# Redistribution of the shifted-difference subtractions between VectorE and GpSimd in the attention stage

A Trainium2 kernel in raw Bass, reviewed for correctness before it was run.

## The reference

~~~python
import numpy as np
import jax
import jax.numpy as jnp
def _softmax(x, axis=-1):
    return jax.nn.softmax(x, axis=axis)
def _gelu(x):
    return jax.nn.gelu(x, approximate=True)
def _silu(x):
    return jax.nn.silu(x)
def _sigmoid(x):
    return jax.nn.sigmoid(x)
def _layernorm(x, axis=-1, eps=1e-05):
    m = jnp.mean(x, axis=axis, keepdims=True)
    v = jnp.var(x, axis=axis, keepdims=True)
    return (x - m) / jnp.sqrt(v + eps)
def _scatter_add(tgt, idx, src, axis=0):
    return tgt.at[idx].add(src)
def _segment_sum(src, seg, n):
    return jax.ops.segment_sum(src, seg, n)
kernel_name = 'mk_conv_seq_d2_conv_nchw32_r4_3a845d'
def setup_inputs(seed: int=0):
    np.random.seed(seed)
    _w = jnp.asarray
    def _rec_inputs():
        import jax
        import jax.numpy as jnp
        _gk = jax.random.key(seed)
        x = 7.22e-05 + 1 * jax.random.normal(jax.random.fold_in(_gk, 1), (16, 32, 32, 32), jnp.float32)
        return x
    x = _rec_inputs()
    def _L0_conv_setup():
        import jax, jax.numpy as jnp
        import numpy as np
        B, C, H, W = (16, 32, 32, 32)
        K = 8
        HP, WP = (H // K, W // K)
        P = HP * WP
        key = jax.random.key(seed)
        k1, k2 = jax.random.split(key)
        x = jax.random.normal(k1, (B, C, H, W), dtype=jnp.float32)
        g_weight = jax.random.normal(k2, (C * P, C * P), dtype=jnp.float32) * (1.0 / np.sqrt(C * P))
        return {'x': x, 'g_weight': g_weight}
    _L0_conv_all = _L0_conv_setup()
    _L0_conv_in = {k: v for k, v in _L0_conv_all.items() if k in ('g_weight',)}
    del _L0_conv_all
    def _L1_conv_setup():
        import jax, jax.numpy as jnp
        import numpy as np
        from jax import lax
        SHIFTS = (1, 3)
        DN = ('NCHW', 'OIHW', 'NCHW')
        def _diff_kernels(C):
            w1 = np.array([[[-1, 0, 0], [0, 1, 0], [0, 0, 0]], [[0, -1, 0], [0, 1, 0], [0, 0, 0]], [[0, 0, -1], [0, 1, 0], [0, 0, 0]], [[0, 0, 0], [-1, 1, 0], [0, 0, 0]]], dtype=np.float32)
            w1 = w1.reshape(4, 1, 3, 3)
            w2 = w1[:, :, ::-1, ::-1].copy()
            k1 = jnp.asarray(np.tile(w1, (C, 1, 1, 1)))
            k2 = jnp.asarray(np.tile(w2, (C, 1, 1, 1)))
            return (k1, k2)
        def _dwconv(x, w, dilation, groups):
            return lax.conv_general_dilated(x, w, window_strides=(1, 1), padding='SAME', rhs_dilation=(dilation, dilation), feature_group_count=groups, dimension_numbers=DN)
        def _spatial_attention(cen):
            B, C, H, W = cen.shape
            k1, k2 = _diff_kernels(C)
            outs = []
            for shift in SHIFTS:
                o1 = _dwconv(cen, k1, shift, C)
                o2 = _dwconv(cen, k2, shift, C)
                prod = (o1 * o2).reshape(B, C, 4, H, W)
                outs.append(jnp.min(prod, axis=2))
            out = jnp.stack(outs, axis=-1)
            return jnp.max(out, axis=-1) + jnp.mean(out, axis=-1)
        key = jax.random.key(seed)
        k1, k2, k3 = jax.random.split(key, 3)
        B, C, H, W = (8, 32, 64, 64)
        cen = jax.random.normal(k1, (B, C, H, W), dtype=jnp.float32)
        mask = jnp.ones((B, 1, H, W), dtype=jnp.float32)
        dw_weight = jax.random.normal(k2, (C, 1, 3, 3), dtype=jnp.float32) * 0.1
        pw_weight = jax.random.normal(k3, (C, C, 1, 1), dtype=jnp.float32) * 0.1
        return {'cen': cen, 'mask': mask, 'dw_weight': dw_weight, 'pw_weight': pw_weight}
    _L1_conv_all = _L1_conv_setup()
    _L1_conv_in = {k: v for k, v in _L1_conv_all.items() if k in ('mask', 'dw_weight', 'pw_weight')}
    del _L1_conv_all
    return {'x': x, 'L0_conv_g_weight': _L0_conv_in['g_weight'], 'L1_conv_mask': _L1_conv_in['mask'], 'L1_conv_dw_weight': _L1_conv_in['dw_weight'], 'L1_conv_pw_weight': _L1_conv_in['pw_weight']}
def reference(x, L0_conv_g_weight, L1_conv_mask, L1_conv_dw_weight, L1_conv_pw_weight):
    import jax
    import jax.numpy as jnp
    def _L0_conv_ref(x, g_weight):
        import jax, jax.numpy as jnp
        import numpy as np
        B, C, H, W = (16, 32, 32, 32)
        K = 8
        HP, WP = (H // K, W // K)
        P = HP * WP
        n, c, Hh, Ww = x.shape
        k = K
        hp, wp = (Hh // k, Ww // k)
        p = hp * wp
        residual = x
        xp = x.reshape(n, c, hp, k, wp, k).transpose(0, 1, 2, 4, 3, 5)
        xf = xp.reshape(n, c * p, k, k)
        out = jnp.einsum('oi,nikj->nokj', g_weight, xf)
        out = out.reshape(n, c, hp, wp, k, k).transpose(0, 1, 2, 4, 3, 5).reshape(n, c, Hh, Ww)
        return out + residual
    def _L1_conv_ref(cen, mask, dw_weight, pw_weight):
        import jax, jax.numpy as jnp
        import numpy as np
        from jax import lax
        SHIFTS = (1, 3)
        DN = ('NCHW', 'OIHW', 'NCHW')
        def _diff_kernels(C):
            w1 = np.array([[[-1, 0, 0], [0, 1, 0], [0, 0, 0]], [[0, -1, 0], [0, 1, 0], [0, 0, 0]], [[0, 0, -1], [0, 1, 0], [0, 0, 0]], [[0, 0, 0], [-1, 1, 0], [0, 0, 0]]], dtype=np.float32)
            w1 = w1.reshape(4, 1, 3, 3)
            w2 = w1[:, :, ::-1, ::-1].copy()
            k1 = jnp.asarray(np.tile(w1, (C, 1, 1, 1)))
            k2 = jnp.asarray(np.tile(w2, (C, 1, 1, 1)))
            return (k1, k2)
        def _dwconv(x, w, dilation, groups):
            return lax.conv_general_dilated(x, w, window_strides=(1, 1), padding='SAME', rhs_dilation=(dilation, dilation), feature_group_count=groups, dimension_numbers=DN)
        def _spatial_attention(cen):
            B, C, H, W = cen.shape
            k1, k2 = _diff_kernels(C)
            outs = []
            for shift in SHIFTS:
                o1 = _dwconv(cen, k1, shift, C)
                o2 = _dwconv(cen, k2, shift, C)
                prod = (o1 * o2).reshape(B, C, 4, H, W)
                outs.append(jnp.min(prod, axis=2))
            out = jnp.stack(outs, axis=-1)
            return jnp.max(out, axis=-1) + jnp.mean(out, axis=-1)
        C = cen.shape[1]
        out = lax.stop_gradient(_spatial_attention(cen))
        g = _dwconv(out, dw_weight, 1, C)
        g = lax.conv_general_dilated(g, pw_weight, (1, 1), 'SAME', dimension_numbers=DN)
        out_mask = jax.nn.sigmoid(g)
        return cen * out_mask + cen
    def _gn(v, G=16, eps=1e-05):
        B_, C_, H_, W_ = v.shape
        g = v.reshape(B_, G, C_ // G, H_, W_)
        m = jnp.mean(g, axis=(2, 3, 4), keepdims=True)
        s = jnp.var(g, axis=(2, 3, 4), keepdims=True)
        return ((g - m) / jnp.sqrt(s + eps)).reshape(v.shape)
    def _ln_c(v, eps=1e-06):
        m = jnp.mean(v, axis=1, keepdims=True)
        s = jnp.var(v, axis=1, keepdims=True)
        return (v - m) / jnp.sqrt(s + eps)
    def _ln_t(v, eps=1e-05):
        m = jnp.mean(v, axis=-1, keepdims=True)
        s = jnp.var(v, axis=-1, keepdims=True)
        return (v - m) / jnp.sqrt(s + eps)
    def _to_tokens(v):
        B_, C_, H_, W_ = v.shape
        return v.reshape(B_, C_, H_ * W_).transpose(0, 2, 1)
    def _from_tokens(t, like):
        B_, C_, H_, W_ = like.shape
        return t.transpose(0, 2, 1).reshape(B_, C_, H_, W_)
    x = _L0_conv_ref(x, L0_conv_g_weight)
    x = _L1_conv_ref(x, L1_conv_mask, L1_conv_dw_weight, L1_conv_pw_weight)
    return x
_drawn_inputs = setup_inputs
def setup_inputs(seed=0):
    import zlib
    import numpy as np
    out = dict(_drawn_inputs(seed))
    spreads = {}
    factors = {}
    for name, (base, spread) in spreads.items():
        noise = np.random.default_rng([zlib.crc32(name.encode()), seed]).standard_normal(out[name].shape)
        drawn = base * np.exp(spread * noise) if base else spread * noise
        out[name] = jnp.asarray(drawn.astype(out[name].dtype))
    for name, factor in factors.items():
        out[name] = (out[name] * factor).astype(out[name].dtype)
    return out
~~~

## The kernel before

This version passed the check below.

~~~python
import concourse.bass as bass
from concourse import mybir
from contextlib import ExitStack
def build(nc, first, x, g_weight, taps, out):
    f32 = mybir.dt.float32
    ALU = mybir.AluOpType
    ACT = mybir.ActivationFunctionType
    N, C, H, W = 16, 32, 32, 32
    QUADS = 4
    P = QUADS * C
    G = N // QUADS
    HALF = G // 2
    K = 8
    HP, WP = H // K, W // K
    BANK = 512
    PAD = 3
    CW = W + 2 * PAD
    AW = W + 2
    TAPS = 3
    SHIFTS = (1, 3)
    DIRS = ((1, 1), (1, 0), (1, -1), (0, 1))
    ND = len(DIRS)
    PLANES = [(s * dy, s * dx) for s in SHIFTS for dy, dx in DIRS]
    NP = len(PLANES)
    SLOT_BANKS = 6
    SUM_BANK = 2
    SMALL = (0, 1, 2, 3, 4, 5, 0, 1)
    SMALL_NEXT = (2, 3, 4, 5, 0, 1, 2, 3)
    WIDE = (0, 2, 4, 0, 2, 2, 0, 4)
    WIDE_AFTER_SUM = (0, 0, 2, 4, 0, 2, 0, 4)
    SMALL_AFTER_SUM = (0, 1, 0, 1, 2, 3, 4, 5)
    SLOT_BANK = (SMALL, SMALL_NEXT, WIDE, WIDE_AFTER_SUM, WIDE_AFTER_SUM, SMALL_AFTER_SUM)
    S_ROWS = [(max(0, K * h - PAD), min(H, K * (h + 1) - PAD)) for h in [0] + list(range(HP + 1))]
    T = len(S_ROWS)
    S_IMGS = [(0, G // 2), (G // 2, G)] + [(0, G)] * (T - 2)
    PIECES = [(h, g0, g1, w) for h in range(HP) for g0, g1 in (S_IMGS[:2] if h == 0 else [(0, G)])
              for w in range(0, WP, 2)]
    CEN_FOR = [min(len(PIECES), 2 * (t + 1)) for t in range(T)]
    SR = BANK // (G * W)
    LAST = H // SR - 1
    V_ROWS = [(SR * s, SR * (s + 1)) for s in range(LAST)] + [(SR * LAST, H - SR // 2), (H - SR // 2, H)]
    STRIPS = len(V_ROWS)
    AFTER = [min(t for t in range(T) if S_IMGS[t][1] == G and S_ROWS[t][1] >= min(H, r1 + 1)) for _, r1 in V_ROWS]
    AFTER_ROW = [min(H, r1 + 1) for _, r1 in V_ROWS]
    UNITS = [(0,), (1, 2), (3, 4), (5,), (6,), (7,), (8,)]
    UNIT_OF = [i for i, strips in enumerate(UNITS) for _ in strips]
    STAGE_OF = [0, 1, 2, 0, 3, 4, 5]
    N_STAGES = 3
    DVE_SUBTRACTS = [(0, 0), (0, 4), (1, 4)]
    PE_SUBTRACTS = [(3, 5), (4, 5), (4, 1), (5, 1), (5, 5)]
    MOVE_AFTER = {(0, 2): 2, (0, 4): 3, (1, 0): 4, (1, 3): 5, (1, 6): 6, (2, 0): 7, (2, 2): 8, (2, 4): 9}
    DIFFERENCES_AFTER = {(2, 6): [0], (2, 7): [1], (3, 6): [2], (4, 4): [3, 4]}
    DIFFERENCES_BEFORE_STRIP = {1: [2], 3: [3, 4]}
    GATE_AFTER = {(3, 4): 0, (4, 1): 1, (4, 7): 2}
    KEEP_AFTER = {3: 0, 4: 0, 5: 1}
    POOL_UNITS = 3
    RESULT_AFTER = [(4, 1), (4, 6), (5, NP - 1)]
    OWN_AFTER = {(0, 3): (1, 2), (0, NP - 1): (2, HP)}
    PE_SUMS = range(2, T - 1)
    SUM_BEFORE_STRIP = {0: 2, 3: 3, 5: 4}
    STORE_AFTER = {2: 0, 4: 1, 6: 2}
    N_WINDOWS = 3
    WARM_BEFORE_X = 2
    WARM_BEFORE_SUM = {}
    WARM_BEFORE_STRIP = {3: 1, 5: 5}
    ACT_WINDOWS = {(5, 2): [(5, 2), (5, 3)], (5, 5): [(6, 2), (6, 3)]}
    with ExitStack() as ctx:
        def sb(name, shape):
            return ctx.enter_context(nc.sbuf_tensor(name, shape, f32))
        def sem(name):
            return ctx.enter_context(nc.semaphore(name))
        IN_WINDOW = QUADS * SR * G * AW
        stage_at = max(N_WINDOWS * IN_WINDOW, N * K * W + WP * HP * WP * C)
        early = sb("early", [P, stage_at + (N_STAGES - 1) * G * K * W])
        W_BAND = WP * WP * C
        X_HALF = QUADS * WP * HALF * K * K
        CHUNK = WP * C + QUADS * HALF * K * K
        x_at = WP * CHUNK
        w_at = x_at + X_HALF
        chunk = [early[:, k * CHUNK:(k + 1) * CHUNK] for k in range(WP)]
        chunk_w = [c[:, 0:WP * C].rearrange("p (m c) -> p m c", m=WP) for c in chunk]
        chunk_x = [c[:, WP * C:CHUNK].rearrange("p (q f) -> p q f", q=QUADS) for c in chunk]
        x_rest = early[:, x_at:w_at].rearrange("p (w q f) -> p w q f", q=QUADS, w=WP)
        w_rest = early[:, w_at:w_at + (HP - 1) * W_BAND].rearrange("p (h m k c) -> p h m k c", h=HP - 1, m=WP, k=WP)
        w_rest_diag = early[:, w_at:w_at + (HP - 1) * W_BAND].rearrange("p (h f) -> p h f", h=HP - 1)
        window = [early[:, i * IN_WINDOW:(i + 1) * IN_WINDOW].rearrange("p (q f) -> p q f", q=QUADS)
                  for i in range(N_WINDOWS)]
        stage_places = [stage_at, 2 * IN_WINDOW, stage_at + G * K * W]
        stage = [early[:, at:at + G * K * W] for at in stage_places]
        stage += [early[:, i * BANK:(i + 1) * BANK] for i in range(max(STAGE_OF) + 1 - N_STAGES)]
        cen = sb("cen", [P, H + 2 * PAD, G, CW])
        att = sb("att", [P, H + 2, G, AW])
        u = [sb(f"u{j}", [P, (H if dy else K) + dy, G, W + abs(dx)]) for j, (dy, dx) in enumerate(PLANES)]
        m1 = [sb(f"m1_{i}", [P, G * K * W]) for i in range(2)]
        m3 = sb("m3", [P, G * K * W])
        eye = sb("eye", [P, BANK + P])
        minus = sb("minus", [P, P])
        warm_sigmoid = sb("warm_sigmoid", [P, 1])
        own = sb("own", [P, HP, C])
        taps_sb = sb("taps_sb", [P, 2, TAPS + C])
        wc = sb("wc", [P, 2, TAPS, C])
        slots = ctx.enter_context(nc.psum_tensor("slots", [P, SLOT_BANKS * BANK], f32))
        acc = ctx.enter_context(nc.psum_tensor("acc", [P, 2 * BANK], f32))
        chunk_loaded = [sem(f"chunk_loaded_{k}") for k in range(WP)]
        x_loaded = sem("x_loaded")
        w_loaded = sem("w_loaded")
        taps_loaded = sem("taps_loaded")
        window_loaded = [sem("window_loaded_0"), sem("window_loaded_1")]
        last_window_dve = sem("last_window_dve")
        last_window_act = sem("last_window_act")
        part_copied = sem("part_copied")
        windows_padded = sem("windows_padded")
        stored = [sem(f"stored_{i}") for i in range(len(stage))]
        eye_zeroed = sem("eye_zeroed")
        eye_ready = sem("eye_ready")
        cen_padded = sem("cen_padded")
        att_padded = sem("att_padded")
        own_zeroed = sem("own_zeroed")
        own_ready = sem("own_ready")
        minus_zeroed = sem("minus_zeroed")
        minus_ready = sem("minus_ready")
        chunk_ready = sem("chunk_ready")
        w_ready = sem("w_ready")
        subtracted = sem("subtracted")
        u_moved = sem("u_moved")
        wc_ready = sem("wc_ready")
        mixed = sem("mixed")
        cen_ready = sem("cen_ready")
        u_ready = sem("u_ready")
        u_ready_dve = sem("u_ready_dve")
        u_copied = sem("u_copied")
        multiplied = sem("multiplied")
        compared = sem("compared")
        summed = sem("summed")
        least = sem("least")
        m3_kept = sem("m3_kept")
        weighed = sem("weighed")
        att_ready = sem("att_ready")
        convolved = sem("convolved")
        sigmoid_ready = sem("sigmoid_ready")
        gate_ready = sem("gate_ready")
        gated_pool = sem("gated_pool")
        gated = sem("gated")
        def pixels(t):
            return (S_IMGS[t][1] - S_IMGS[t][0]) * (S_ROWS[t][1] - S_ROWS[t][0]) * W
        def u_new(j, t):
            dy = PLANES[j][0]
            r0, r1 = S_ROWS[t]
            return (r0 + (dy if r0 else 0), r1 + dy)
        def u_rows(j, r0, r1, col, t):
            base = 0 if PLANES[j][0] else S_ROWS[t][0]
            return u[j][:, r0 - base:r1 - base, slice(*S_IMGS[t]), col:col + W]
        def subtract(eng, j, t):
            dy, dx = PLANES[j]
            r0, r1 = u_new(j, t)
            g = slice(*S_IMGS[t])
            left, wide = PAD + min(0, dx), W + abs(dx)
            base = 0 if dy else S_ROWS[t][0]
            return eng.tensor_tensor(
                u[j][:, r0 - base:r1 - base, g],
                cen[:, PAD + r0:PAD + r1, g, left:left + wide],
                cen[:, PAD + r0 - dy:PAD + r1 - dy, g, left - dx:left - dx + wide], ALU.subtract)
        def here(j, t):
            return u_rows(j, *S_ROWS[t], max(0, -PLANES[j][1]), t)
        def ahead(j, t):
            dy, dx = PLANES[j]
            r0, r1 = S_ROWS[t]
            return u_rows(j, r0 + dy, r1 + dy, max(0, dx), t)
        def packed(ap, t):
            return ap[:, 0:pixels(t)].rearrange("p (y g x) -> p y g x", g=S_IMGS[t][1] - S_IMGS[t][0], x=W)
        def slot(j, t):
            at = SLOT_BANK[t][j] * BANK
            return slots[:, at:at + pixels(t)]
        def slot_px(j, t):
            return packed(slot(j, t), t)
        def n_compared(j, t):
            return NP * t - 2 * t + (ND - 1) * (j // ND) + j % ND
        def n_att(t):
            return t + 1 + len([i for i in PE_SUMS if i <= t])
        def n_att_strip(s):
            t = AFTER[s]
            first_half = t in PE_SUMS and AFTER_ROW[s] <= S_ROWS[t][0] + SR
            return n_att(t) - (1 if first_half else 0)
        def half_rows(t, b):
            r0 = S_ROWS[t][0] + SR * b
            return att[:, 1 + r0:1 + r0 + SR, :, 1:1 + W]
        def banks_of(j, t):
            return range(SLOT_BANK[t][j], SLOT_BANK[t][j] - (-pixels(t) // BANK))
        def wait_freed(eng, j, t):
            if j == "sum":
                eng.wait_ge(att_ready, n_att(t))
            elif j == NP - 1 and t in PE_SUMS:
                eng.wait_ge(least, t - PE_SUMS[0] + 1)
            elif j == NP - 1:
                eng.wait_ge(att_ready, n_att(t))
            elif j % ND == 0:
                eng.wait_ge(multiplied, NP * t + j + 1)
            else:
                eng.wait_ge(compared, n_compared(j, t))
        def wait_slot(eng, j, t):
            held = {}
            for t0 in range(max(0, t - 1), t + 1):
                for j0 in range(NP if t0 < t else j):
                    for bank in banks_of(j0, t0):
                        held[bank] = (j0, t0)
                if t0 < t and t0 in PE_SUMS:
                    held[SUM_BANK] = held[SUM_BANK + 1] = ("sum", t0)
            for j0, t0 in dict.fromkeys(held[bank] for bank in banks_of(j, t) if bank in held):
                wait_freed(eng, j0, t0)
        def x_images(k, q, g0):
            if g0:
                return x_rest[:, k, q]
            at = chunk_x[k][:, q]
            return bass.AP(tensor=at.tensor, offset=at.offset,
                           ap=[list(at.ap[0]), [x_rest[:, k, q].offset - at.offset, G // HALF], [1, HALF * K * K]])
        def difference_px(i):
            t, j = PE_SUBTRACTS[i]
            r0, r1 = u_new(j, t)
            at = BANK * (i % 2) if r1 - r0 <= SR else 0
            return acc[:, at:at + (r1 - r0) * G * W]
        def first_mixed(w):
            n = HALF * K * K
            return acc[:, w * BANK:w * BANK + n] if w < 2 else slots[:, (w + 2) * BANK:(w + 2) * BANK + n]
        def mixed_px(g0, g1, w):
            if g1 == HALF:
                return first_mixed(w).rearrange("p (g y x) -> p g y x", g=HALF, x=K)
            at = w * G * K * K
            return acc[:, at + g0 * K * K:at + g1 * K * K].rearrange("p (g y x) -> p g y x", g=g1 - g0, x=K)
        def cen_px(h, g0, g1, w):
            return cen[:, PAD + K * h:PAD + K * (h + 1), g0:g1, PAD + K * w:PAD + K * (w + 1)].rearrange(
                "p y g x -> p g y x")
        def att_px(t):
            r0, r1 = S_ROWS[t]
            return att[:, 1 + r0:1 + r1, slice(*S_IMGS[t]), 1:1 + W]
        def conv_bank(s):
            n = G * (V_ROWS[s][1] - V_ROWS[s][0]) * W
            if s >= LAST:
                return slots[:, BANK * (s - LAST):BANK * (s - LAST) + n]
            return acc[:, (s + 1) % 2 * BANK:((s + 1) % 2 + 1) * BANK]
        def unit_conv(i):
            return acc[:] if len(UNITS[i]) == 2 else conv_bank(UNITS[i][0])
        def unit_px(ap):
            return ap.rearrange("p (y g x) -> p y g x", g=G, x=W)
        def unit_rows(i):
            return V_ROWS[UNITS[i][0]][0], V_ROWS[UNITS[i][-1]][1]
        def staged(i):
            r0, r1 = unit_rows(i)
            return unit_px(stage[STAGE_OF[i]][:, 0:G * (r1 - r0) * W])
        def cen_rows(i):
            r0, r1 = unit_rows(i)
            return cen[:, PAD + r0:PAD + r1, :, PAD:PAD + W]
        def result(eng, i):
            eng.wait_ge(gate_ready, i + 1)
            return eng.tensor_tensor(staged(i), staged(i), cen_rows(i), ALU.mult)
        EARLY_PARTS = [(q, dy, *rows) for q in range(QUADS) for dy, rows in enumerate(((0, 2), (0, 1), (3, 4)))]
        PARTS_OF = {LAST: [(q, 2, 0, 2) for q in range(QUADS)] + [(q, 1, 1, 2) for q in range(QUADS)],
                    LAST + 1: [(q, dy, 2, 4) for dy in range(2) for q in range(QUADS)]
                              + [(q, 2, 2, 3) for q in range(QUADS)]}
        DVE_PARTS, ACT_PARTS, POOL_PARTS = ({LAST: PARTS_OF[LAST][a:b], LAST + 1: PARTS_OF[LAST + 1][c:d]}
                                            for a, b, c, d in ((0, 4, 0, 5), (4, 7, 5, 9), (7, 8, 9, 12)))
        def last_part(q, dy, a, b):
            first = SR * LAST + dy
            return (window[2][C * dy:C * (dy + 1), q, G * AW * a:G * AW * b],
                    att[C * q:C * (q + 1), first + a:first + b].rearrange("p y g x -> p (y g x)"))
        def window_source(s, q):
            first = att[C * q:C * (q + 1), SR * s:SR * (s + 1)].rearrange("p y g x -> p (y g x)")
            return bass.AP(tensor=first.tensor, offset=first.offset,
                           ap=[list(first.ap[0]), [G * AW, TAPS], list(first.ap[1])])
        ACT_ISSUES = [part for parts in ACT_WINDOWS.values() for part in parts]
        block = ctx.enter_context(nc.Block())
        @block.sync
        def _(sp):
            for k in (0, 2):
                sp.dma_start(chunk[k], first[:, k * CHUNK:(k + 1) * CHUNK]).then_inc(chunk_loaded[k], 16)
            sp.dma_start(taps_sb[:].rearrange("p a f -> p (a f)"), taps[:, :]).then_inc(taps_loaded, 16)
            sp.wait_ge(chunk_loaded[0], 16)
            sp.dma_start(early[:, x_at:w_at], x[:, :]).then_inc(x_loaded, 16)
            sp.dma_start(early[:, w_at:w_at + (HP - 1) * W_BAND], g_weight[:, :]).then_inc(w_loaded, 16)
            def store(i):
                r0, r1 = unit_rows(i)
                if i < POOL_UNITS:
                    sp.wait_ge(gated_pool, i + 1)
                else:
                    sp.wait_ge(gated, i - POOL_UNITS + 1)
                sp.dma_start(out[:, G * r0 * W:G * r1 * W],
                             stage[STAGE_OF[i]][:, 0:G * (r1 - r0) * W]).then_inc(stored[STAGE_OF[i]], 16)
            sp.wait_ge(att_padded, 1)
            sp.wait_ge(mixed, len(PIECES))
            n = N_WINDOWS * IN_WINDOW
            r = -(-n // ((WP - 1) * P))
            sp.dma_start(early[TAPS * C:P, 0:n].rearrange("p (r f) -> p r f", r=r),
                         eye[TAPS * C:P, 0:n // r].rearrange("p (r f) -> p r f", r=1).to_broadcast(
                             [P - TAPS * C, r, n // r])).then_inc(windows_padded, 16)
            for s in range(LAST):
                sp.wait_ge(att_ready, n_att_strip(s))
                if s >= 2:
                    sp.wait_ge(convolved, s - 1)
                for q in range(QUADS):
                    if (s, q) not in ACT_ISSUES:
                        sp.dma_start(window[s % 2][0:TAPS * C, q], window_source(s, q)
                                     ).then_inc(window_loaded[s % 2], 16)
                if s in STORE_AFTER:
                    store(STORE_AFTER[s])
            for i in range(len(STORE_AFTER), len(UNITS)):
                store(i)
            for k in range(len(stage)):
                sp.wait_ge(stored[k], 16 * STAGE_OF.count(k))
        @block.gpsimd
        def _(pool):
            nc.gpsimd.memset(eye[:, 0:BANK], 0.0).then_inc(eye_zeroed, 1)
            mid = eye[:, BANK:BANK + P]
            nc.gpsimd.memset(mid, 0.0).then_inc(eye_zeroed, 1)
            pool.wait_ge(eye_zeroed, 2)
            nc.gpsimd.affine_select(out=mid, in_=mid, compare_op=ALU.not_equal, fill=1.0, base=0,
                                    pattern=[[-1, P]], channel_multiplier=1).then_inc(eye_ready, 1)
            nc.gpsimd.memset(own[:], 0.0).then_inc(own_zeroed, 1)
            pool.wait_ge(own_zeroed, 1)
            nc.gpsimd.affine_select(out=own[:], in_=own[:], compare_op=ALU.not_equal, fill=1.0, base=0,
                                    pattern=[[-1, HP], [-HP, C]], channel_multiplier=1).then_inc(own_ready, 1)
            nc.gpsimd.memset(minus[:], 0.0).then_inc(minus_zeroed, 1)
            pool.wait_ge(minus_zeroed, 1)
            nc.gpsimd.affine_select(out=minus[:], in_=minus[:], compare_op=ALU.not_equal, fill=-1.0, base=0,
                                    pattern=[[-1, P]], channel_multiplier=1).then_inc(minus_ready, 1)
            for edge in (att[:, 0], att[:, H + 1], att[:, 1:H + 1, :, 0], att[:, 1:H + 1, :, W + 1]):
                last = nc.gpsimd.memset(edge, 0.0)
            last.then_inc(att_padded, 1)
            def add_own(h0, h1):
                at = w_rest_diag[:, h0 - 1:h1 - 1]
                diag = bass.AP(tensor=at.tensor, offset=at.offset,
                               ap=[list(at.ap[0]), [W_BAND, h1 - h0], [(WP + 1) * C, WP], [1, C]])
                pool.wait_ge(w_loaded, 16)
                return nc.gpsimd.tensor_tensor(
                    diag, diag, own[:, h0:h1].rearrange("p h (r c) -> p h r c", r=1).to_broadcast(
                        [P, h1 - h0, WP, C]), ALU.add)
            pool.wait_ge(cen_padded, 1)
            for t in range(T):
                pool.wait_ge(cen_ready, CEN_FOR[t])
                if t == 0:
                    pool.wait_ge(u_ready_dve, 1)
                for j in range(NP):
                    if (t, j) not in DVE_SUBTRACTS + PE_SUBTRACTS:
                        if PLANES[j][0] == 0 and t >= 1:
                            pool.wait_ge(multiplied, NP * (t - 1) + j + 1)
                        subtract(nc.gpsimd, j, t).then_inc(u_ready, 1)
                    if (t, j) in RESULT_AFTER:
                        result(pool, RESULT_AFTER.index((t, j))).then_inc(gated_pool, 1)
                    if (t, j) in OWN_AFTER:
                        add_own(*OWN_AFTER[t, j]).then_inc(w_ready, 1)
            pool.wait_ge(att_ready, n_att(T - 2))
            pool.wait_ge(stored[1], 16)
            pool.wait_ge(u_ready, NP * T - len(DVE_SUBTRACTS) - len(PE_SUBTRACTS))
            pool.wait_ge(gated_pool, POOL_UNITS)
            for n, part in enumerate(EARLY_PARTS):
                if n:
                    pool.wait_ge(part_copied, n)
                nc.gpsimd.tensor_copy(*last_part(*part)).then_inc(part_copied, 1)
            pool.wait_ge(att_ready, n_att(T - 1))
            for n, part in enumerate(POOL_PARTS[LAST] + POOL_PARTS[LAST + 1]):
                pool.wait_ge(part_copied, len(EARLY_PARTS) + n)
                nc.gpsimd.tensor_copy(*last_part(*part)).then_inc(part_copied, 1)
        @block.scalar
        def _(act):
            for k in (1, 3):
                act.dma_start(chunk[k], first[:, k * CHUNK:(k + 1) * CHUNK]).then_inc(chunk_loaded[k], 16)
            act.wait_ge(eye_zeroed, 1)
            nc.scalar.activation(warm_sigmoid[:], eye[:, 0:1], ACT.Sigmoid)
            def move_mixed(i):
                h, g0, g1, w0 = PIECES[i]
                if i == 0:
                    act.wait_ge(cen_padded, 1)
                act.wait_ge(mixed, i + 1)
                for w in (w0, w0 + 1):
                    last = nc.scalar.activation(cen_px(h, g0, g1, w), mixed_px(g0, g1, w), ACT.Copy)
                last.then_inc(cen_ready, 1)
            def copy_ahead(j, t):
                n_dve = len([p for p in DVE_SUBTRACTS if p <= (t, j)])
                if (t, j) in DVE_SUBTRACTS:
                    act.wait_ge(u_ready_dve, n_dve)
                elif (t, j) in PE_SUBTRACTS:
                    act.wait_ge(u_moved, PE_SUBTRACTS.index((t, j)) + 1)
                else:
                    n_pe = len([p for p in PE_SUBTRACTS if p <= (t, j)])
                    act.wait_ge(u_ready, NP * t + j + 1 - n_dve - n_pe)
                wait_slot(act, j, t)
                nc.scalar.activation(slot_px(j, t), ahead(j, t), ACT.Copy).then_inc(u_copied, 1)
            def move_difference(i):
                t, j = PE_SUBTRACTS[i]
                r0, r1 = u_new(j, t)
                act.wait_ge(subtracted, i + 1)
                nc.scalar.activation(u[j][:, r0:r1].rearrange("p y g x -> p (y g x)"), difference_px(i),
                                     ACT.Copy).then_inc(u_moved, 1)
            def keep_m3(t):
                act.wait_ge(compared, n_compared(NP - 1, t))
                for b in range(2):
                    half = slice(b * BANK, (b + 1) * BANK)
                    nc.scalar.activation(m3[:, half], slot(NP - 1, t)[:, half], ACT.Copy).then_inc(m3_kept, 1)
            def gate(i):
                at = unit_conv(i)
                act.wait_ge(convolved, UNITS[i][-1] + 1)
                nc.scalar.activation(at, at, ACT.Sigmoid).then_inc(sigmoid_ready, 1)
                if i >= POOL_UNITS:
                    return
                act.wait_ge(sigmoid_ready, i + 1)
                if STAGE_OF[i] in STAGE_OF[:i]:
                    act.wait_ge(stored[STAGE_OF[i]], 16 * STAGE_OF[:i].count(STAGE_OF[i]))
                nc.scalar.activation(staged(i), unit_px(at), ACT.Copy, bias=1.0).then_inc(gate_ready, 1)
            move_mixed(0)
            for t in range(T):
                for j in range(NP):
                    copy_ahead(j, t)
                    if t - 1 in PE_SUMS and j == KEEP_AFTER[t]:
                        keep_m3(t - 1)
                    for s, q in ACT_WINDOWS.get((t, j), []):
                        act.wait_ge(att_ready, n_att_strip(s))
                        act.wait_ge(convolved, s - 1)
                        act.dma_start(window[s % 2][0:TAPS * C, q], window_source(s, q)
                                      ).then_inc(window_loaded[s % 2], 16)
                    if (t, j) in MOVE_AFTER:
                        move_mixed(MOVE_AFTER[t, j])
                    for i in DIFFERENCES_AFTER.get((t, j), []):
                        move_difference(i)
                    if (t, j) in GATE_AFTER:
                        gate(GATE_AFTER[t, j])
            act.wait_ge(att_ready, n_att(T - 1))
            act.wait_ge(stored[1], 16)
            for strip in (LAST, LAST + 1):
                for part in ACT_PARTS[strip]:
                    last = nc.scalar.activation(*last_part(*part), ACT.Copy)
                last.then_inc(last_window_act, 1)
            for i in range(len(GATE_AFTER), len(UNITS)):
                gate(i)
        @block.vector
        def _(dve):
            for edge in (cen[:, 0:PAD], cen[:, PAD + H:],
                         cen[:, PAD:PAD + H, :, 0:PAD], cen[:, PAD:PAD + H, :, PAD + W:]):
                last = nc.vector.memset(edge, 0.0)
            last.then_inc(cen_padded, 1)
            dve.wait_ge(own_ready, 1)
            for k in range(WP):
                dve.wait_ge(chunk_loaded[k], 16)
                nc.vector.tensor_tensor(chunk_w[k][:, k], chunk_w[k][:, k], own[:, 0], ALU.add).then_inc(chunk_ready, 1)
            dve.wait_ge(taps_loaded, 16)
            for a in range(2):
                nc.vector.scalar_tensor_tensor(
                    wc[:, a], taps_sb[:, a, TAPS:].rearrange("p (r c) -> p r c", r=1).to_broadcast([P, TAPS, C]), -0.5,
                    taps_sb[:, a, 0:TAPS].rearrange("p (k r) -> p k r", r=1).to_broadcast([P, TAPS, C]),
                    ALU.mult, ALU.mult).then_inc(wc_ready, 1)
            h, g0, g1, w0 = PIECES[1]
            dve.wait_ge(mixed, 2)
            for w in (w0, w0 + 1):
                last = nc.vector.tensor_copy(cen_px(h, g0, g1, w), mixed_px(g0, g1, w))
            last.then_inc(cen_ready, 1)
            def multiply(j, t):
                dve.wait_ge(u_copied, NP * t + j + 1)
                if j % ND == 0:
                    m = (m1[t % 2], m3)[j // ND]
                    nc.vector.tensor_tensor(packed(m, t), slot_px(j, t), here(j, t),
                                            ALU.mult).then_inc(multiplied, 1)
                else:
                    nc.vector.tensor_tensor(slot_px(j, t), slot_px(j, t), here(j, t),
                                            ALU.mult).then_inc(multiplied, 1)
            def compare(j, t):
                n = pixels(t)
                m = (m1[t % 2], m3)[j // ND]
                dve.wait_ge(multiplied, NP * t + j + 1)
                if j % ND > 1:
                    dve.wait_ge(compared, n_compared(j, t) - 1)
                dst = slot(j, t) if j == NP - 1 else m[:, 0:n]
                nc.vector.tensor_tensor(dst, slot(j, t), m[:, 0:n], ALU.max).then_inc(compared, 1)
            def take_least(t):
                dve.wait_ge(m3_kept, 2 * (t - PE_SUMS[0] + 1))
                dve.wait_ge(compared, n_compared(NP - 1, t))
                nc.vector.tensor_tensor(att_px(t), packed(m1[t % 2], t), slot_px(NP - 1, t), ALU.min).then_inc(least, 1)
            def finish(t):
                dve.wait_ge(least, t - PE_SUMS[0] + 1)
                for b in range(2):
                    dve.wait_ge(summed, 2 * (t - PE_SUMS[0]) + b + 1)
                    at = slots[:, (SUM_BANK + b) * BANK:(SUM_BANK + b + 1) * BANK]
                    nc.vector.scalar_tensor_tensor(
                        half_rows(t, b), half_rows(t, b), 2.0, at.rearrange("p (y g x) -> p y g x", g=G, x=W),
                        ALU.mult, ALU.add).then_inc(att_ready, 1)
            dve.wait_ge(cen_ready, CEN_FOR[0])
            subtract(nc.vector, 0, 0).then_inc(u_ready_dve, 1)
            n_weighed = 0
            for t in range(T):
                begin = [("m", 0), ("least", t - 1), ("m", 1), ("finish", t - 1)]
                if t == T - 1:
                    begin = [("m", 0), ("m", 1), ("least", t - 1), ("finish", t - 1)]
                for what, j in begin + [("x", 1), ("m", 2), ("m", 3), ("x", 2), ("m", 4), ("x", 3), ("m", 5), ("m", 6),
                                        ("x", 5), ("m", 7), ("x", 6), ("x", 7)]:
                    if what == "m":
                        if (t, j + 2) in DVE_SUBTRACTS:
                            dve.wait_ge(cen_ready, CEN_FOR[t])
                            subtract(nc.vector, j + 2, t).then_inc(u_ready_dve, 1)
                        multiply(j, t)
                    elif what == "x":
                        compare(j, t)
                    elif t - 1 in PE_SUMS:
                        (take_least if what == "least" else finish)(t - 1)
                if t in PE_SUMS:
                    continue
                n = pixels(t)
                dve.wait_ge(compared, n_compared(NP - 1, t))
                nc.vector.scalar_tensor_tensor(m3[:, 0:n], m1[t % 2][:, 0:n], 3.0, slot(NP - 1, t), ALU.mult,
                                               ALU.add).then_inc(weighed, 1)
                nc.vector.scalar_tensor_tensor(slot(NP - 1, t), slot(NP - 1, t), 3.0, m1[t % 2][:, 0:n], ALU.mult,
                                               ALU.add).then_inc(weighed, 1)
                n_weighed += 2
                dve.wait_ge(weighed, n_weighed)
                nc.vector.tensor_tensor(att_px(t), slot_px(NP - 1, t), packed(m3, t), ALU.min).then_inc(att_ready, 1)
            dve.wait_ge(att_ready, n_att(T - 1))
            dve.wait_ge(stored[1], 16)
            for strip in (LAST, LAST + 1):
                for part in DVE_PARTS[strip]:
                    last = nc.vector.tensor_copy(*last_part(*part))
                last.then_inc(last_window_dve, 1)
            for i in range(POOL_UNITS, len(UNITS)):
                dve.wait_ge(sigmoid_ready, i + 1)
                if STAGE_OF[i] in STAGE_OF[:i]:
                    dve.wait_ge(stored[STAGE_OF[i]], 16 * STAGE_OF[:i].count(STAGE_OF[i]))
                nc.vector.scalar_tensor_tensor(staged(i), unit_px(unit_conv(i)), 1.0, cen_rows(i),
                                               ALU.add, ALU.mult).then_inc(gated, 1)
        @block.tensor
        def _(pe):
            pe.wait_ge(eye_zeroed, 1)
            def warm(n, at):
                for _ in range(n):
                    nc.tensor.matmul(at, eye[:, 0:P], eye[:, 0:BANK], start=True, stop=True)
            warm(WARM_BEFORE_X, acc[:, 0:BANK])
            ident = eye[:, BANK:BANK + P]
            pe.wait_ge(eye_ready, 1)
            for k in range(WP):
                pe.wait_ge(chunk_ready, k + 1)
                for w in range(WP):
                    for q in range(QUADS):
                        last = nc.tensor.matmul(
                            first_mixed(w)[C * q:C * (q + 1)],
                            chunk_w[k][:, w], chunk_x[k][:, q], start=k == 0, stop=k == WP - 1)
                    if k == WP - 1 and w % 2 == 1:
                        last.then_inc(mixed, 1)
            for i, (h, g0, g1, w0) in enumerate(PIECES):
                if i < 2:
                    continue
                pe.wait_ge(x_loaded, 16)
                if h >= 1:
                    pe.wait_ge(w_ready, min(h, 2))
                pe.wait_ge(cen_ready, max(2, i - 1))
                for w in (w0, w0 + 1):
                    for k in range(WP):
                        for q in range(QUADS):
                            at = w * G * K * K
                            last = nc.tensor.matmul(
                                acc[C * q:C * (q + 1), at + g0 * K * K:at + g1 * K * K],
                                w_rest[:, h - 1, w, k] if h else chunk_w[k][:, w], x_images(k, q, g0),
                                start=k == 0, stop=k == WP - 1)
                last.then_inc(mixed, 1)
            pe.wait_ge(cen_ready, len(PIECES))
            def difference(i):
                t, j = PE_SUBTRACTS[i]
                dy, dx = PLANES[j]
                r0, r1 = u_new(j, t)
                at = difference_px(i)
                if i == 0:
                    pe.wait_ge(minus_ready, 1)
                elif i <= 2:
                    pe.wait_ge(u_moved, i)
                else:
                    pe.wait_ge(gate_ready, 2)
                for b, r in enumerate(range(r0, r1, SR)):
                    if i == 2 and b == 1:
                        pe.wait_ge(gate_ready, 1)
                    rows = min(SR, r1 - r)
                    for weights, y in ((ident, PAD + r), (minus, PAD + r - dy)):
                        last = nc.tensor.matmul(at[:, b * BANK:b * BANK + rows * G * W], weights[:],
                                                cen[:, y:y + rows, :, PAD:PAD + W], start=weights is ident,
                                                stop=weights is minus)
                last.then_inc(subtracted, 1)
            for i in range(2):
                difference(i)
            def add_maxima(t):
                n = pixels(t)
                banks = [(b, min(n, b + BANK)) for b in range(0, n, BANK)]
                if t in WARM_BEFORE_SUM:
                    pe.wait_ge(multiplied, NP * t + NP - 2)
                    warm(WARM_BEFORE_SUM[t], conv_bank(0))
                pe.wait_ge(compared, n_compared(max(i for i in range(NP) if SUM_BANK in banks_of(i, t)), t))
                for m in (m1[t % 2], m3):
                    for b, (b0, b1) in enumerate(banks):
                        if m is m3:
                            pe.wait_ge(m3_kept, 2 * (t - PE_SUMS[0]) + b + 1)
                        last = nc.tensor.matmul(slots[:, SUM_BANK * BANK + b0:SUM_BANK * BANK + b1], ident,
                                                m[:, b0:b1], start=m is not m3, stop=m is m3)
                        if m is m3:
                            last.then_inc(summed, 1)
            def convolve(s):
                if 2 <= s < LAST:
                    pe.wait_ge(gate_ready, UNIT_OF[s - 2] + 1)
                at = conv_bank(s)
                for i in DIFFERENCES_BEFORE_STRIP.get(s, []):
                    difference(i)
                if s in DIFFERENCES_BEFORE_STRIP:
                    pe.wait_ge(u_moved, DIFFERENCES_BEFORE_STRIP[s][-1] + 1)
                warm(WARM_BEFORE_STRIP.get(s, 0), at)
                if s == 0:
                    pe.wait_ge(wc_ready, 2)
                    pe.wait_ge(u_moved, 2)
                    pe.wait_ge(windows_padded, 16)
                if s >= LAST:
                    pe.wait_ge(part_copied, len(EARLY_PARTS) + sum(
                        len(POOL_PARTS[strip]) for strip in range(LAST, s + 1)))
                    pe.wait_ge(last_window_dve, s - LAST + 1)
                    pe.wait_ge(last_window_act, s - LAST + 1)
                    src_window, weights = window[2], wc[:, 1]
                else:
                    pe.wait_ge(window_loaded[s % 2], 16 * QUADS * (s // 2 + 1))
                    src_window, weights = window[s % 2], wc[:, 0]
                r0, r1 = V_ROWS[s]
                y0 = r0 % SR
                for i in range(TAPS):
                    for q in range(QUADS):
                        src = src_window[:, q].rearrange("p (y g x) -> p y g x", g=G, x=AW)
                        last = nc.tensor.matmul(at[C * q:C * (q + 1)], weights[:, i, :],
                                                src[:, y0:y0 + r1 - r0, :, i:i + W],
                                                start=i == 0, stop=i == TAPS - 1)
                last.then_inc(convolved, 1)
            for s in range(STRIPS):
                if s in SUM_BEFORE_STRIP:
                    add_maxima(SUM_BEFORE_STRIP[s])
                convolve(s)
_OUT = ((128, 4096), "float32")
def kernel(**inputs):
    import numpy as _np
    import concourse.bacc as _bacc
    from concourse import mybir as _mybir
    from concourse.bass_utils import run_bass_kernel_spmd as _run
    nc = _bacc.Bacc("TRN2", target_bir_lowering=False, num_devices=1)
    x = _np.asarray(inputs["x"]).reshape(2, 2, 4, 32, 4, 8, 4, 8)
    x = x.transpose(3, 4, 0, 6, 2, 1, 5, 7).reshape(128, 2, 4, 512)
    gw = _np.asarray(inputs["L0_conv_g_weight"]).reshape(32, 4, 4, 32, 4, 4)
    gw = gw.transpose(3, 4, 1, 2, 5, 0).reshape(128, 4, 4, 4, 32)
    first = _np.concatenate([gw[:, 0].transpose(0, 2, 1, 3).reshape(128, 4, 128), x[:, 0]], axis=2).reshape(128, 2560)
    x = x[:, 1].reshape(128, 2048)
    gw = gw[:, 1:].reshape(128, 1536)
    dw = _np.asarray(inputs["L1_conv_dw_weight"]).reshape(32, 3, 3)
    pw = _np.asarray(inputs["L1_conv_pw_weight"]).reshape(32, 32)
    taps = _np.zeros((128, 2, 35), _np.float32)
    for dy in range(3):
        for a, rows in enumerate((slice(dy, 96, 3), slice(32 * dy, 32 * (dy + 1)))):
            taps[rows, a, 0:3] = dw[:, dy]
            taps[rows, a, 3:] = pw.T
    taps = taps.reshape(128, 70)
    arrays, args = {}, []
    for name, a in (("first", first), ("x", x), ("g_weight", gw), ("taps", taps)):
        a = _np.ascontiguousarray(a)
        arrays[f"in_{name}_dram"] = a
        args.append(nc.dram_tensor(f"in_{name}_dram", a.shape, _mybir.dt.from_np(a.dtype), kind="ExternalInput").ap())
    shape, dtype = _OUT
    dt = _mybir.dt.from_np(_np.dtype(dtype))
    args.append(nc.dram_tensor("out_0_dram", shape, dt, kind="ExternalOutput").ap())
    build(nc, *args)
    r = _run(nc, [arrays], core_ids=[0])
    out = _np.asarray(r.results[0]["out_0_dram"]).reshape(4, 32, 32, 4, 32)
    return _np.ascontiguousarray(out.transpose(3, 0, 1, 2, 4)).reshape(16, 32, 32, 32)
~~~

## The change

The attention stage forms eight shifted differences of `cen` per step `t`. GpSimd does most of these subtractions, with some given to VectorE and some to TensorE. This change extends `DVE_SUBTRACTS` with planes (0, 1) and (1, 2), so that VectorE takes two more subtractions in the first two steps, where GpSimd is the bottleneck. GpSimd's skip test, ScalarE's wait counts and VectorE's issue test all derive from the same list, so the list is the only thing edited.

~~~diff
--- before.py
+++ after.py
@@ -45,9 +45,9 @@
     UNITS = [(0,), (1, 2), (3, 4), (5,), (6,), (7,), (8,)]
     UNIT_OF = [i for i, strips in enumerate(UNITS) for _ in strips]
     STAGE_OF = [0, 1, 2, 0, 3, 4, 5]
     N_STAGES = 3
-    DVE_SUBTRACTS = [(0, 0), (0, 4), (1, 4)]
+    DVE_SUBTRACTS = [(0, 0), (0, 1), (0, 4), (1, 2), (1, 4)]
     PE_SUBTRACTS = [(3, 5), (4, 5), (4, 1), (5, 1), (5, 5)]
     MOVE_AFTER = {(0, 2): 2, (0, 4): 3, (1, 0): 4, (1, 3): 5, (1, 6): 6, (2, 0): 7, (2, 2): 8, (2, 4): 9}
     DIFFERENCES_AFTER = {(2, 6): [0], (2, 7): [1], (3, 6): [2], (4, 4): [3, 4]}
     DIFFERENCES_BEFORE_STRIP = {1: [2], 3: [3, 4]}
~~~

## The check

The check is the build for the chip, then a run in the instruction-level simulator with its race detector on. The run must end, and the outputs must be finite and agree with the reference within bounds. The ways it can end:

A. it passes
B. a data race: two accesses to the same memory (SBUF, PSUM or DRAM) that nothing orders, a PSUM bank conflict among them
C. a semaphore race: a wait that different increments can meet, or an increment or clear that is not ordered with a wait and can change what the wait sees
D. deadlock or hang: instructions wait on each other for ever, whether the build finds the cycle, the simulator stops, or the run times out
E. NaN or inf turns up in an output or on the way
F. wrong values: finite, but they differ from the reference by more than the check allows
G. a read of memory that was never written or still holds another tile's data, or an access out of bounds
H. the build refuses the kernel: no space, an operand or instruction that the hardware rules do not allow, or a check of the builder such as low-precision accumulation
I. the chip stops the program with an error

## The review, before the run

The list is read in four places. They must agree on who computes each entry and when.

**GpSimd.** It skips an entry through `if (t, j) not in DVE_SUBTRACTS + PE_SUBTRACTS`. It now omits (0,1) and (1,2). Its final wait `NP * T - len(DVE_SUBTRACTS) - len(PE_SUBTRACTS)` is 48 - 5 - 5 = 38, which equals what it issues.

**ScalarE on `u_ready`.** `NP * t + j + 1 - n_dve - n_pe` remains a correct count of GpSimd's increments. For (0,2) it is 3 - 2 = 1, and GpSimd's first subtraction is now (0,2). Safe.

**VectorE issue points.** This place deserves the least trust. (0,0) is issued explicitly before the loop with `subtract(nc.vector, 0, 0)`. Every other entry is issued only by `if (t, j + 2) in DVE_SUBTRACTS`, reached at `("m", j)` with j from 0 to 7. The reachable planes are therefore 2 and up.
- (0,4) is issued before m 2 of t=0.
- (1,2) is issued before m 0 of t=1.
- (1,4) is issued before m 2 of t=1.
- (0,1) would need j = -1, which the schedule does not contain. No engine computes it.

**ScalarE on `u_ready_dve`.** For (0,1), `n_dve` counts (0,0) and (0,1), so `copy_ahead(1, 0)` executes `act.wait_ge(u_ready_dve, 2)`. Tracing the engines gives:
1. VectorE issues (0,0), so `u_ready_dve` = 1. ScalarE copies (0,0), so `u_copied` = 1, and `multiply(0, 0)` runs.
2. ScalarE reaches `copy_ahead(1, 0)` and waits for `u_ready_dve` >= 2.
3. VectorE's next item is `("m", 1)`. (0,3) is not in the list, so it goes straight to `multiply(1, 0)`, which waits for `u_copied` >= 2.
4. The second `u_ready_dve` increment belongs to (0,4), at `("m", 2)`, behind that wait in VectorE's in-order stream. The second `u_copied` increment is ScalarE's blocked copy.

Each engine waits for the other, and no other engine increments either semaphore. The remaining engines then stop:
- ScalarE never reaches `MOVE_AFTER[(0, 2)]`, so `cen_ready` stays at 2.
- GpSimd finishes t=0 and blocks on `CEN_FOR[1]` = 4.
- TensorE finishes pieces 2 and 3 and blocks at piece 4 on `cen_ready` >= 3.
- SP waits for `mixed` >= 10 with only 4 delivered.

The total is short as well: four VectorE increments occur, while (1,4) needs `n_dve` = 5.

**Could something else appear first?** Before the stall, GpSimd's t=0 subtractions read `cen` after `cen_ready` >= 2 and write separate `u[j]` tensors. `add_own` waits for `w_loaded`, and TensorE waits for `w_ready` before reading those weights. These orderings are unchanged.

The unwritten part of `u[1]` would be a read of uninitialised memory. Its first reader is the blocked ScalarE copy, so that read does not happen.

The (1,2) addition on its own is sound. VectorE waits for `CEN_FOR[1]`, and its pieces 2 and 3 are moved after (0,2) and (0,4). The output goes to images 2 to 3, disjoint from t=0.

No shape, dtype, bank or space allocation changes, so nothing gives the builder a reason to refuse. Numerics are untouched.

Chances: A 2%, B 1%, C 1%, D 93%, E 1%, F 0.5%, G 1%, H 0.3%, I 0.2%.

Forecast: D

## The result

The version deadlocked.

~~~text
DeadlockException: Deadlock detected!
simulate(): machine quiescent with 66 timeline(s) still parked — deadlock:
  core 0 I-152: parked on SemWait { wait: SyncWait { sync_type: semaphore, id: 133, ant_name: Some("cen_ready"), wait_mode: sem_ge_imm, wait_value: Some(4), wait_reg: None }, receive_overhead_ns: 35 }
  core 0 I-153: parked on DeviceAcquire { device: Engine { engine: Pool, component: WAIT_STAGE }, role: OTHER, parts: DeviceParts { mask: 65535, mode: 0 } }
  core 0 I-155: parked on DeviceAcquire { device: Engine { engine: Pool, component: WAIT_STAGE }, role: OTHER, parts: DeviceParts { mask: 65535, mode: 0 } }
  core 0 I-156: parked on DeviceAcquire { device: Engine { engine: Pool, component: WAIT_STAGE }, role: OTHER, parts: DeviceParts { mask: 65535, mode: 0 } }
  core 0 I-157: parked on DeviceAcquire { device: Engine { engine: Pool, component: WAIT_STAGE }, role: OTHER, parts: DeviceParts { mask: 65535, mode: 0 } }
  core 0 I-159: parked on DeviceAcquire { device: Engine { engine: Pool, component: WAIT_STAGE }, role: OTHER, parts: DeviceParts { mask: 65535, mode: 0 } }
  core 0 I-161: parked on DeviceAcquire { device: Engine { engine: Pool, component: WAIT_STAGE }, role: OTHER, parts: DeviceParts { mask: 65535, mode: 0 } }
  core 0 I-162: parked on DeviceAcquire { device: Engine { engine: Pool, component: WAIT_STAGE }, role: OTHER, parts: DeviceParts { mask: 65535, mode: 0 } }
  core 0 I-163: parked on DeviceAcquire { device: Engine { engine: Pool, component: WAIT_STAGE }, role: OTHER, parts: DeviceParts { mask: 65535, mode: 0 } }
  core 0 I-168: parked on DeviceAcquire { device: Engine { engine: Pool, component: ISSUE_QUEUE }, role: OTHER, parts: DeviceParts { mask: 65535, mode: 0 } }
  core 0 I-254: parked on SemWait { wait: SyncWait { sync_type: semaphore, id: 135, ant_name: Some("u_ready_dve"), wait_mode: sem_ge_imm, wait_value: Some(2), wait_reg: None }, receive_overhead_ns: 8 }
  core 0 I-256: parked on DeviceAcquire { device: Engine { engine: Activation, component: WAIT_STAGE }, role: OTHER, parts: DeviceParts { mask: 65535, mode: 0 } }
  core 0 I-258: parked on DeviceAcquire { device: Engine { engine: Activation, component: WAIT_STAGE }, role: OTHER, parts: DeviceParts { mask: 65535, mode: 0 } }
  core 0 I-259: parked on DeviceAcquire { device: Engine { engine: Activation, component: WAIT_STAGE }, role: OTHER, parts: DeviceParts { mask: 65535, mode: 0 } }
  core 0 I-261: parked on DeviceAcquire { device: Engine { engine: Activation, component: WAIT_STAGE }, role: 
~~~

## The repair

A later version passed the same check. Against the failing version:

~~~diff
--- before.py
+++ after.py
@@ -46,7 +46,7 @@
     UNIT_OF = [i for i, strips in enumerate(UNITS) for _ in strips]
     STAGE_OF = [0, 1, 2, 0, 3, 4, 5]
     N_STAGES = 3
-    DVE_SUBTRACTS = [(0, 0), (0, 1), (0, 4), (1, 2), (1, 4)]
+    DVE_SUBTRACTS = [(0, 0), (0, 2), (0, 4), (1, 2), (1, 4)]
     PE_SUBTRACTS = [(3, 5), (4, 5), (4, 1), (5, 1), (5, 5)]
     MOVE_AFTER = {(0, 2): 2, (0, 4): 3, (1, 0): 4, (1, 3): 5, (1, 6): 6, (2, 0): 7, (2, 2): 8, (2, 4): 9}
     DIFFERENCES_AFTER = {(2, 6): [0], (2, 7): [1], (3, 6): [2], (4, 4): [3, 4]}
~~~

## Why

`DVE_SUBTRACTS` only declares which entries VectorE owns. Two places in VectorE's code issue them. One is the explicit `subtract(nc.vector, 0, 0).then_inc(u_ready_dve, 1)` before the loop. The other is the test `if (t, j + 2) in DVE_SUBTRACTS`, which runs at each `("m", j)` item. The items have j from 0 to 7, so the test reaches only planes 2 and up. The new entry (0, 1) would need j = -1.

The other users of the list treated (0, 1) as VectorE's. GpSimd skipped it through `if (t, j) not in DVE_SUBTRACTS + PE_SUBTRACTS`. ScalarE counted it in `n_dve` and expected an increment of `u_ready_dve`.

In code order on ScalarE:
1. `copy_ahead(0, 0)` waits for `u_ready_dve` >= 1 and adds 1 to `u_copied`.
2. `copy_ahead(1, 0)` counts (0, 0) and (0, 1), so it waits for `u_ready_dve` >= 2.

In code order on VectorE:
1. The explicit subtraction raises `u_ready_dve` to 1.
2. `("m", 0)` finds (0, 2) absent from the list and runs `multiply(0, 0)`.
3. `("m", 1)` finds (0, 3) absent and enters `multiply(1, 0)`, which waits for `u_copied` >= 2.
4. `("m", 2)` would issue (0, 4), the second increment of `u_ready_dve`.

ScalarE's second copy waits for step 4 on VectorE. Step 4 stands behind step 3, which waits for ScalarE's second copy. No other engine increments either semaphore.

The tool shows the ScalarE half: I-254 is parked on `u_ready_dve` with `wait_value: Some(2)`, and later Activation instructions are parked behind it at `WAIT_STAGE`. I-152, followed by Pool instructions, is parked on `cen_ready` with `wait_value: Some(4)`. That is GpSimd's `CEN_FOR[1]` = 4. `cen_ready` stops at 2, because the third increment comes from ScalarE's move of piece 2, which `MOVE_AFTER` places after (0, 2).

The repair replaces (0, 1) with (0, 2). `("m", 0)` of t=0 now issues (0, 2) before `multiply(0, 0)`, so the second increment no longer stands behind a wait on ScalarE's second copy. GpSimd computes (0, 1) again, and `copy_ahead(1, 0)` waits for `u_ready` >= 0 + 1 + 1 - 1 = 1, its first increment.

The VectorE issue order is now (0,0), (0,2), (0,4), (1,2), (1,4). It matches the list one for one, so `n_dve` runs 1 to 5 against five increments. GpSimd's total stays 48 - 5 - 5 = 38. This cures the fault: every declared entry has an issuer that comes early enough.

The (1, 2) entry stands in both the failing and the passing version, so it is not the cause. `PE_SUBTRACTS` and `MOVE_AFTER` are unchanged. Dropping (0, 1) and keeping the other four entries should also work by the same counts (not run).

The printed report is cut off, so VectorE's wait on `u_copied` is derived from the code. No timings are shown, so nothing settles whether moving the work saves time.

## On a chip

The same hang should occur on a chip, because the cycle lies in the program's own waits and does not depend on a checker's rule. This rests on the code and on the Trainium skill, "Debugging Trainium Hangs", which lists an unsatisfiable set of semaphore waits among the usual causes of a kernel hang; no chip run is shown.

## The review in hindsight

The review was right in both letter and mechanism. The deciding step was to ask of each list entry which line issues it: "(0,1) would need j = -1, which the schedule does not contain. No engine computes it." It then set the wait of `copy_ahead(1, 0)` for `u_ready_dve` >= 2 against the place of the next increment, "behind that wait in VectorE's in-order stream".

Both waits visible in the report were predicted with their values: ScalarE on `u_ready_dve` >= 2, and GpSimd on `CEN_FOR[1]` = 4. It also asked whether the unwritten part of `u[1]` would be read first, and closed that by showing that its first reader is the blocked copy. Its finding that the (1,2) entry is sound is borne out by the repair, which keeps that entry and passes.

The states it gives for VectorE, TensorE and SP follow from the code, but the cut-off report does not show them.

## What to carry to other kernels

When a table says which engine owns a piece of work, check that the owner's code has a line that issues every entry, as well as that the other engines skip it and count it. An issue test written with an offset, such as `j + 2`, cannot reach the first entries, and a special case before the loop may cover only some of them. Then place each increment in its engine's in-order stream, and confirm that no wait in front of it needs, directly or through other engines, something that the waiting engine does only after it has received that increment.
